# A change to a kernel

A Trainium2 kernel in raw Bass. Each change is traced through the code before it is run; then its result is given, and at the end why.

## The inputs

From the reference program:

~~~python
kernel_name = 'mk_cond_seq_d4_seqx_r4_331e31'
~~~

The reference program's inputs, by name, type and shape:

~~~text
x: float32 [16, 256, 256]
cond_1024: float32 [16, 256]
mask_BxS_bk0: bool [16, 256]
L0_cond_W_mod: float32 [256, 1536]
L0_cond_b_mod: float32 [1536]
L0_cond_W_qkv: float32 [256, 3072]
L0_cond_W_out: float32 [1024, 256]
L0_cond_b_out: float32 [256]
L0_cond_W1: float32 [256, 1024]
L0_cond_b1: float32 [1024]
L0_cond_W2: float32 [1024, 256]
L0_cond_b2: float32 [256]
L1_cond_norm1_w: float32 [256]
L1_cond_film1_w: float32 [256, 512]
L1_cond_film1_b: float32 [512]
L1_cond_q_w: float32 [256, 256]
L1_cond_q_b: float32 [256]
L1_cond_k_w: float32 [256, 256]
L1_cond_k_b: float32 [256]
L1_cond_v_w: float32 [256, 256]
L1_cond_v_b: float32 [256]
L1_cond_proj_w: float32 [256, 256]
L1_cond_proj_b: float32 [256]
L1_cond_norm2_w: float32 [256]
L1_cond_film2_w: float32 [256, 512]
L1_cond_film2_b: float32 [512]
L1_cond_mlp_w1: float32 [256, 1024]
L1_cond_mlp_b1: float32 [1024]
L1_cond_mlp_w2: float32 [1024, 256]
L1_cond_mlp_b2: float32 [256]
L2_cond_qkv_w: float32 [256, 768]
L2_cond_proj_w: float32 [256, 256]
L2_cond_proj_b: float32 [256]
L2_cond_fc1_w: float32 [256, 1024]
L2_cond_fc1_b: float32 [1024]
L2_cond_fc2_w: float32 [1024, 256]
L2_cond_fc2_b: float32 [256]
L2_cond_ada1_w: float32 [256, 256]
L2_cond_ada1_b: float32 [256]
L2_cond_ada2_w: float32 [256, 1536]
L2_cond_ada2_b: float32 [1536]
L3_cond_W_ada: float32 [256, 256]
L3_cond_b_ada: float32 [256]
L3_cond_ln1_g: float32 [256]
L3_cond_ln1_b: float32 [256]
L3_cond_Wqkv: float32 [3072, 256]
L3_cond_qn_g: float32 [64]
L3_cond_qn_b: float32 [64]
L3_cond_kn_g: float32 [64]
L3_cond_kn_b: float32 [64]
L3_cond_Wout: float32 [256, 1024]
L3_cond_mlp_g: float32 [256]
L3_cond_mlp_b: float32 [256]
L3_cond_Wgate: float32 [8, 256]
L3_cond_fc1s: float32 [8, 1024, 256]
L3_cond_b1s: float32 [8, 1024]
L3_cond_fc2s: float32 [8, 256, 1024]
L3_cond_b2s: float32 [8, 256]
~~~

## The kernel

This version passes the check below. Parts that the changes do not touch are left out, as marked.

~~~python
import math
from contextlib import ExitStack, contextmanager
import numpy as np
import concourse.bass as bass
from concourse import mybir
F32 = mybir.dt.float32
F32R = mybir.dt.float32r
U8 = mybir.dt.uint8
U32 = mybir.dt.uint32
I32 = mybir.dt.int32
ALU = mybir.AluOpType
ACT = mybir.ActivationFunctionType
AX = mybir.AxisListType
P = 128
B, N, D = 16, 256, 256
# ... lines 16 to 36 left out
NROW = 3584
# ... lines 38 to 53 left out
def conditioning(nc, t, g):
    with semaphores(nc, g, "c") as sem, ExitStack() as ctx:
# ... lines 56 to 62 left out
        rows_b, raw = sb("rows", [B, NROW]), sb("raw", [B, 1536])
# ... lines 64 to 143 left out
        def _(dve):
# ... lines 145 to 153 left out
            for n in range(3):
                dve.wait_ge(ada_done, n + 1)
                V.tensor_tensor(raw[:, 512 * n:512 * (n + 1)], ada_ps[n][0:B, :], rows_b[:, ab + 512 * n:ab + 512 * (n + 1)],
                                ALU.add).then_inc(raw_done, 1)
            dve.wait_ge(raw_done, 3)
            for half, name in ((0, "L2a"), (1, "L2m")):
                o, at = 768 * half, GATE_AT[name]
                V.scalar_tensor_tensor(gates[:, at, :], raw[:, o + 256:o + 512], 1.0, raw[:, o + 512:o + 768],
                                       ALU.add, ALU.mult).then_inc(gate_done, 1)
                V.tensor_tensor(gates[:, at + 1, :], raw[:, o:o + 256], raw[:, o + 512:o + 768], ALU.mult).then_inc(gate_done, 1)
# ... lines 164 to 194 left out
def home_weights(nc, t, g, nm, stage):
# ... lines 196 to 198 left out
    for k in range(KD):
        at, raw = slice(1024 * k, 1024 * k + 1024), stage[:, k % slots, :]
        pieces.append((t[nm + "_w1"][k * P:(k + 1) * P, :], raw, raw, home[0][:, at], home[1][:, at]))
    for n in range(2):
        at, raw = slice(1024 * n, 1024 * n + 1024), stage[:, (KD + n) % slots, :]
        pieces.append((t[nm + "_w2"][4 * n * P:4 * (n + 1) * P, :].rearrange("(c p) n -> p c n", p=P),
                       raw.rearrange("p (c n) -> p c n", n=D), raw, home[2][:, at], home[3][:, at]))
# ... lines 206 to 210 left out
    def scalar_share(act, n):
        _, _, raw, hi, _ = pieces[n]
        act.wait_ge(landed[n], 16 * (turn + 1))
        nc.scalar.activation(hi, raw, ACT.Copy).then_inc(hi_done, 1)
    def vector_share(dve, n):
        _, _, raw, hi, lo = pieces[n]
        dve.wait_ge(hi_done, 4 * turn + n + 1)
        nc.vector.tensor_tensor(lo, raw, hi.bitcast(F32), ALU.subtract).then_inc(lo_done, 1)
# ... lines 219 to 271 left out
def head256(nc, t, g, nm):
    with semaphores(nc, g, nm) as sem, ExitStack() as ctx:
# ... lines 274 to 279 left out
        raw = sb("raw", [P, 4, KD * D])
# ... lines 281 to 292 left out
        prob, prob_t = sb("prob", [P, TT, N]), sb("prob_t", [P, TT, N])
# ... lines 294 to 304 left out
        s_done, mx_done, nmx_done, p_done, share_done = sem("s_done"), sem("mx_done"), sem("nmx_done"), sem("p"), sem("share_done")
        pt_done, pt_taken, pv_done, ohi_done, olo_done = sem("pt_done"), sem("pt_taken"), sem("pv"), sem("ohi"), sem("olo")
# ... lines 307 to 309 left out
        def _(sp):
            for n, name in enumerate(names):
                sp.dma_start(raw[:, n, :].rearrange("p (k n) -> p k n", n=D),
# ... lines 313 to 320 left out
            def gated_wait(s, val):
                pool.wait_ge(s, val)
                pool.sem_inc(passed, 1)
# ... lines 324 to 341 left out
        def _(act):
# ... lines 343 to 354 left out
            def exponentials(j):
                for qt in range(TT):
                    act.wait_ge(nmx_done, TT * j + qt + 1)
                    A(prob[:, qt, :], s_ps[qt][:, 0:N], ACT.Exp, bias=nmx[:, qt:qt + 1], scale=scale,
                      accum_out=total[:, qt:qt + 1]).then_inc(p_done, 1)
            def body(i, more, more2):
# ... lines 361 to 374 left out
                act.wait_ge(pv_done, i + 1)
# ... lines 376 to 379 left out
            for n in range(4):
                act.wait_ge(w_in[n], 16)
                A(w_hi[:, n, :], raw[:, n, :], ACT.Copy).then_inc(whi_done, 1)
# ... lines 383 to 391 left out
        def _(pe):
# ... lines 393 to 429 left out
            def scores(j, first):
                pe.wait_ge(qklo_done, KD * j + KD)
                if not first:
                    pe.wait_ge(p_done, TT * j)
# ... lines 434 to 438 left out
            def turn_probs(j, first):
# ... lines 440 to 443 left out
                for qt in range(TT):
                    pe.wait_ge(p_done, TT * j + qt + 1)
                    for kt in range(TT):
                        last = nc.tensor.transpose(pt_ps[:, kt * N + qt * P:kt * N + (qt + 1) * P],
                                                   prob[:, qt, kt * P:(kt + 1) * P], g["ident"][:])
                last.then_inc(pt_done, 1)
            def weighted(j, first):
# ... lines 451 to 454 left out
                for c in range(KD):
                    for kt in range(TT):
                        last = mm(o_ps[:, c * N:(c + 1) * N], v[:, kt, c * P:(c + 1) * P], prob_t[:, kt, :],
                                  start=(kt == 0), stop=(kt == TT - 1))
                last.then_inc(pv_done, 1)
# ... lines 460 to 500 left out
        def _(dve):
# ... lines 502 to 543 left out
            def take_values(j, first):
                if not first:
                    dve.wait_ge(pv_done, j)
# ... lines 547 to 549 left out
            def shares(j, first):
                dve.wait_ge(p_done, TT * j + TT)
# ... lines 552 to 599 left out
            for n in range(4):
                dve.wait_ge(whi_done, n + 1)
                V.tensor_tensor(w_lo[:, n, :], raw[:, n, :], w_hi[:, n, :].bitcast(F32), ALU.subtract).then_inc(wlo_done, 1)
# ... lines 603 to 621 left out
def heads64_ahead(nc, t, g, sem):
# ... lines 623 to 625 left out
    means, raw = sb("L3a_means", [P, 8, 8]), g["raw"]
# ... lines 627 to 629 left out
    for half in range(2):
        for name, w in (("L3a_wq", wq), ("L3a_wk", wk)):
            for k in range(KD):
                at = slice(512 * half, 512 * half + 512)
                pieces.append((t[name][k * P:(k + 1) * P, at], raw[:, len(pieces), :], w[0][:, k, at], w[1][:, k, at]))
# ... lines 635 to 662 left out
def heads64(nc, t, g, nm):
    qknorm, gated = nm == "L3a", nm == "L0a"
    U, VP, PAIRS, EPS = 8, 4, 4, 1e-5
    cols = g["cols"]
    col = lambda n: cols[:, COL_AT[n]:COL_AT[n] + 1]
    with semaphores(nc, g, nm) as sem, ExitStack() as ctx:
# ... lines 669 to 674 left out
        v_bank = lambda n: ((turns[3], turns[1]) if qknorm else (turns[0], turns[1]))[n] if n < 2 else ((sum_ps, o_ps) if qknorm else (o_ps, sum_ps))[n - 2]
        qk_bank = lambda c: turns[(c if c < 6 else 2 * c - 5) % 4 if qknorm else c % 4]
        score_bank = lambda u, h: turns[2 + h] if gated and u == 1 else s_ps[h]
        scale_bank = lambda u: turns[(2, 0, 2, 0, 2, 3, 0, 1)[u]]
        if qknorm:
# ... lines 680 to 692 left out
        prob = sb("prob", [P, 4, 2, 512])
# ... lines 694 to 696 left out
        o_hi, o_lo, o32 = sb("o_hi", [P, 2, 512], F32R), sb("o_lo", [P, 2, 512], F32R), sb("o32", [P, 2, 512])
        xm, xn = prob[:, 2, 0, :].rearrange("p (k n) -> p k n", n=N), prob[:, 2, 1, :].rearrange("p (t d) -> p t d", d=D)
        if qknorm:
            raw = g["raw"]
            o_raw = raw[:, PAIRS:U, :]
            sq = prob[:, 0:2, :, :].rearrange("p s h n -> p (s h) n")
            lnv, rstdq = prob[:, 3, 0, :], prob[:, 3, 1, :]
            rq = [sb("rq", [P, 512], F32R)[:], shift[:, 2:4, :, :, :].rearrange("p s h t q -> p (s h t q)")]
            spread_q = sb("spread_q", [P, U * P], F32R)
            eps_col, var_sel = sb("eps_col", [P, 1]), sb("var_sel", [P, 2, 32])
            low_half, sign_q = sb("low_half", [P, 1]), sb("sign_q", [P, 1])
        else:
            o_raw = sb("o_raw", [P, PAIRS, 512])[:]
        if gated:
            gate, y = sb("gate", [P, 2, D]), sb("y", [P, TT, D])
            weights = home_weights(nc, t, g, "L0m", sb("w_stage", [P, 2, 1024])[:])
        landed, v_landed, o_landed = ([sem(f"{x}{n}") for n in range(size)] for x, size in (("landed", 8), ("vland", 2), ("oland", 2)))
        hi_done, lo_done, pre, made, spread_in, spread_done = (sem(x) for x in (
            "hi_done", "lo_done", "pre", "made", "spread_in", "spread_done"))
        wv_hi, wv_done, wo_hi, wo_done, rows_made = (sem(x) for x in ("wv_hi", "wv_done", "wo_hi", "wo_done", "rows_made"))
        stats_done, aggr_done, ve_done, rstd_done, xn_done = (sem(x) for x in ("stats", "aggr", "ve", "rstd", "xn"))
        ln_done, xm_done, xhi_done, xlo_done = sem("ln"), sem("xm"), sem("xhi"), sem("xlo")
        qk_done, qkhi_done, qklo_done, vps_done, v_done = (sem(x) for x in ("qk", "qkhi", "qklo", "vps", "v"))
        s_done, mx_done, shift_done, half_done, st_done, p_done = (sem(x) for x in ("s", "mx", "shift", "half", "st", "p"))
        pv_done, sums_done, o_done = sem("pv"), sem("sums"), sem("o")
        rsum_done, rsum_hi_done, both_done, halves_done = sem("rsum"), sem("rsum_hi"), sem("both"), sem("halves")
        over_done, on_done, ohi_done, olo_done = sem("over"), sem("on"), sem("ohi"), sem("olo")
        out_done, taken, gate_in, xh_done, ep_done = (sem(x) for x in ("out", "taken", "gate_in", "xh", "ep"))
        passed, passed_dve = sem("passed"), sem("passed_dve")
        if qknorm:
            consts = sem("consts")
            raw_done, sq_done, var_done, lnv_done, rstdq_done, rqhi_done, rqlo_done = (
                sem(x) for x in ("raw", "sq", "var", "lnv", "rstdq", "rqhi", "rqlo"))
            scale_done, qn_done, sel_made = sem("scale"), sem("qn"), sem("sel_made")
        pieces = []
        for half in range(2 * gated):
            for j, (name, w) in enumerate((("_wq", wq), ("_wk", wk))):
                for k in range(KD):
                    at = slice(512 * half, 512 * half + 512)
# ... lines 736 to 742 stand in the diff
        SPREADS = 128 + 128 * qknorm
        @block.sync
        def _(sp):
            for n, (src, dst, _, _) in enumerate(pieces):
                sp.dma_start(dst, src).then_inc(landed[n], 16)
            for k in range(KD):
                sp.dma_start(v_stage[k], t[nm + "_wv"][k * P:(k + 1) * P, :]).then_inc(v_landed[k], 16)
            if gated:
                at = GATE_AT[nm]
                for j in range(2):
                    sp.dma_start(gate[:, j, :], t["gate_rows"][at + j, 0, :].partition_broadcast(P)).then_inc(gate_in, 16)
            sp.wait_ge(pre, 1)
            heads = t["spread_" + nm][0:2 * U, :]
            by_sum = heads.rearrange("(r q) n -> q r n", q=4)
            for q in range(4):
                for low in range(2):
                    at_row = 32 * q + PAIRS * low
                    sp.dma_start(spread32[at_row:at_row + PAIRS, :], by_sum[q]).then_inc(spread_in, 16)
            if qknorm:
                by_var = heads.rearrange("(r e h) n -> e r h n", e=4, h=2)
                for low in range(2):
                    for e in range(4):
                        at = 32 * e + 16 * low
                        sp.dma_start(spread_q32[at:at + 4, :], by_var[e].rearrange("r h n -> r h n")).then_inc(spread_in, 16)
            for n in range(2):
                if n:
                    sp.wait_ge(wo_done, 1)
                else:
                    sp.wait_ge(wv_done, 2)
                sp.dma_start(o_stage.rearrange("p (c n) -> p c n", n=D),
                             t[nm + "_wo"][4 * n * P:4 * (n + 1) * P, :].rearrange("(c p) n -> p c n", p=P)).then_inc(o_landed[n], 16)
            if gated:
                with sp.Fori(0, B - 2) as i:
                    sp.wait_ge(ep_done, i + 1)
                    for j in range(2):
                        sp.dma_start(gate[:, j, :], t["gate_rows"][at + j, bass.ds(i + 1, 1), :].squeeze(0).partition_broadcast(P)).then_inc(gate_in, 16)
                sp.wait_ge(qk_done, U * B)
                weights[0](sp, 0)
                weights[0](sp, 1)
                sp.wait_ge(ep_done, B - 1)
                for j in range(2):
                    sp.dma_start(gate[:, j, :], t["gate_rows"][at + j, B - 1, :].partition_broadcast(P)).then_inc(gate_in, 16)
                weights[0](sp, 2)
                weights[0](sp, 3)
            if qknorm:
                sp.wait_ge(qklo_done, U * B)
                sp.dma_start(raw[:, 0:PAIRS, :].rearrange("p (k a) n -> p k (a n)", k=KD),
                             t["moe_w1"].rearrange("e (k p) n -> e p k n", p=P)[0]).then_inc(g["first_w1_in"], 16)
            clear_used(sp, g)
        @block.gpsimd
        def _(pool):
            def gated_wait(s, val):
                pool.wait_ge(s, val)
                pool.sem_inc(passed, 1)
            def token_rstd(i):
                gated_wait(ve_done, i + 1)
                nc.gpsimd.tensor_tensor(rstd[:], ve[:], g["mhalf"][:, 0:TT], ALU.pow).then_inc(rstd_done, 1)
            def tail(j):
                gated_wait(gate_in, 32 * j + 32)
                gated_wait(xn_done, j + 1)
                tiles, row = g["x"][:, bass.ds(j * TT, TT), :], gate[:, 1, :]
                nc.gpsimd.tensor_tensor(tiles, tiles, row.unsqueeze(1).to_broadcast([P, TT, D]), ALU.add).then_inc(xh_done, 1)
            nc.gpsimd.memset(o_raw, 0.0).then_inc(pre, 1)
            token_rstd(0)
            nc.gpsimd.tensor_tensor(neg64[:], g["neg_ident"][:, 0:64], g["neg_ident"][:, 64:128], ALU.add).then_inc(pre, 1)
            nc.gpsimd.memset(sum_sel[:], 0.0).then_inc(made, 1)
            gated_wait(made, 1)
            nc.gpsimd.memset(sum_sel[:, 0, 2 * PAIRS:32], 1.0).then_inc(made, 1)
            for r in range(PAIRS):
                nc.gpsimd.memset(sum_sel[:, r, r:r + 1], 1.0).then_inc(made, 1)
                nc.gpsimd.memset(sum_sel[:, r, PAIRS + r:PAIRS + r + 1], 1.0).then_inc(made, 1)
            for k in range(KD):
                gated_wait(wv_hi, k + 1)
                nc.gpsimd.tensor_tensor(wv[1][:, k, :], v_stage[k], wv[0][:, k, :].bitcast(F32), ALU.subtract).then_inc(wv_done, 1)
            def output_weights():
                for n in range(2):
                    src, cs = o_stage.rearrange("p (c n) -> p c n", n=D), slice(4 * n, 4 * n + 4)
                    gated_wait(o_landed[n], 16)
# ... lines 821 to 830 stand in the diff
                for r in range(2):
                    for at in (2 * r, 16 + 2 * r):
                        nc.gpsimd.tensor_copy(var_sel[:, r, at:at + 2], g["pair_sel"][:, 30:32]).then_inc(sel_made, 1)
                gated_wait(made, 2 + 2 * PAIRS)
                def shift_of(i, u):
                    gated_wait(mx_done, 2 * (U * i + u) + 2)
# ... lines 837 to 847 stand in the diff
                body(0)
                with pool.Fori(1, B - 1) as i:
                    token_rstd(i + 1)
                    body(i)
                body(B - 1)
            else:
                def o_low(j, n):
                    gated_wait(ohi_done, PAIRS * j + n + 1)
                    nc.gpsimd.tensor_tensor(o_lo[:, n % 2, :], o32[:, n % 2, :], o_hi[:, n % 2, :].bitcast(F32), ALU.subtract).then_inc(olo_done, 1)
                def body(i, first=False):
# ... lines 858 to 864 stand in the diff
                gated_wait(wo_done, 2)
                body(0, True)
                with pool.Fori(1, B - 1) as i:
                    token_rstd(i + 1)
                    body(i)
                body(B - 1)
                for n in range(PAIRS):
                    o_low(B - 1, n)
        @block.scalar
        def _(act):
            A = nc.scalar.activation
            def x_hi(i):
                act.wait_ge(xm_done, i + 1)
                A(xt[0][:], xm, ACT.Copy).then_inc(xhi_done, 1)
            def row_high(j):
                act.wait_ge(rsum_done, j + 1)
                A(rsum_hi[:], rsum[:], ACT.Identity, scale=sign[:]).then_inc(rsum_hi_done, 1)
            def o_high(j, n):
                act.wait_ge(on_done, PAIRS * j + n + 1)
                if n >= 2:
                    act.wait_ge(out_done, PAIRS * j + n - 1)
                A(o_hi[:, n % 2, :], o32[:, n % 2, :], ACT.Copy).then_inc(ohi_done, 1)
            def body(i, first, final):
                def qk_high(c):
                    act.wait_ge(qk_done, U * i + c + 1)
                    A(qk_hi[:, c, :], qk_bank(c)[:], ACT.Copy).then_inc(qkhi_done, 1)
                def raw_copy(c):
                    act.wait_ge(qk_done, U * i + c + 1)
                    if c >= PAIRS and not first:
                        act.wait_ge(on_done, PAIRS * (i - 1) + c - PAIRS + 1)
                    A(raw[:, c, 0:N], qk_bank(c)[:, 0:N], ACT.Identity, scale=col("qn_g2"))
                    A(raw[:, c, N:2 * N], qk_bank(c)[:, N:2 * N], ACT.Identity, scale=col("kn_g2")).then_inc(raw_done, 1)
                    if c == 4:
                        act.wait_ge(var_done, 2 * i + 1)
                    elif c == 0 and not first:
                        act.wait_ge(sums_done, i)
                    A(sq[:, c % 4, :], qk_bank(c)[:], ACT.Square).then_inc(sq_done, 1)
                def norm_rows(half):
                    act.wait_ge(var_done, 2 * i + half + 1)
                    if half:
                        act.wait_ge(rqlo_done, 2 * i + 1)
                    elif first:
                        act.wait_ge(wv_done, 2)
                    A(lnv, sum_ps[:], ACT.Ln, bias=eps_col[:], scale=1.0 / 64).then_inc(lnv_done, 1)
                    act.wait_ge(lnv_done, 2 * i + half + 1)
                    A(rstdq, lnv, ACT.Exp, scale=-0.5).then_inc(rstdq_done, 1)
                    act.wait_ge(rstdq_done, 2 * i + half + 1)
                    A(rq[half], rstdq, ACT.Identity, scale=sign_q[:]).then_inc(rqhi_done, 1)
                def qn_high(u):
                    act.wait_ge(qn_done, U * i + u + 1)
                    A(qk_hi[:, u, 0:N], raw[:, u, 0:N], ACT.Identity, bias=col("qn_b2"))
                    A(qk_hi[:, u, N:2 * N], raw[:, u, N:2 * N], ACT.Identity, bias=col("kn_b2")).then_inc(qkhi_done, 1)
                def v_copy(n):
                    tt, c0 = n % 2, 512 * (n // 2)
                    act.wait_ge(vps_done, VP * i + n + 1)
# ... lines 920 to 925 stand in the diff
                    if qknorm:
                        act.wait_ge(qklo_done, U * i + PAIRS + p + 1)
                    A(o_raw[:, p, :], o_ps[:], ACT.Copy).then_inc(o_done, 1)
                for c in range(U):
                    if c == 1 and not first:
                        row_high(i - 1)
                    if qknorm and c >= 3 and c < 7 and not first:
                        o_high(i - 1, c - 3)
                    if qknorm:
                        raw_copy(c)
                        if c == 4:
                            norm_rows(0)
                        if c == 7:
                            qn_high(0)
                            qn_high(1)
                    else:
                        qk_high(c)
                        if c >= 4 and not first:
                            o_high(i - 1, c - 4)
                if qknorm:
                    v_copy(0)
                    norm_rows(1)
                    qn_high(2)
                    v_copy(1)
                    for u in range(3, 6):
                        qn_high(u)
                    v_copy(2)
                else:
                    v_copy(0)
                    v_copy(1)
                for p in range(PAIRS + 1):
                    if p == 1 and not final:
                        act.wait_ge(xlo_done, i + 2)
                    if p < PAIRS:
                        exp(2 * p, 0)
                        exp(2 * p, 1)
                        exp(2 * p + 1, 0)
                        if p:
                            exp(2 * p + 1, 1)
                    if p:
                        output(p - 1)
                    else:
                        v_copy(3 if qknorm else 2)
                        exp(1, 1)
                    if p == 0:
                        if not qknorm:
# ... lines 972 to 974 left out
                        if qknorm:
# ... lines 976 to 980 left out
            if qknorm:
                nc.scalar.preload_act_table_set("natural_log_exp_and_others")
            x_hi(0)
            act.wait_ge(rows_made, 4 if qknorm else 2)
# ... lines 985 to 992 left out
            if qknorm:
# ... lines 994 to 1005 left out
        def _(pe):
            mm = nc.tensor.matmul
            def three(out, lhs, rhs, start, stop):
                mm(out, lhs[0], rhs[0], start=start, stop=False, skip_group_check=True)
                mm(out, lhs[1], rhs[0], start=False, stop=False, skip_group_check=True)
                return mm(out, lhs[0], rhs[1], start=False, stop=stop, skip_group_check=True)
# ... lines 1012 to 1039 left out
            def body(i, first, final):
                def qk(c, j=i):
                    if gated and first and c == 4:
                        pe.wait_ge(lo_done, 8)
                    if c >= 4:
                        pe.wait_ge(sq_done if qknorm else qklo_done, U * j + ((1, 2, 4, 6)[c - 4] if qknorm else c - 3))
# ... lines 1046 to 1051 left out
                def variances(r):
# ... lines 1053 to 1061 left out
                    for e in range(4):
                        last = mm(sum_ps[32 * e:32 * e + 32, :], var_sel[:, r, :], sq[:, e, :],
                                  start=(r == 0), stop=(r == 1), skip_group_check=True)
                    last.then_inc(var_done, 1)
                def values(n):
                    tt, c0 = n % 2, 512 * (n // 2)
                    if n < 2:
                        pe.wait_ge(sq_done if qknorm else qklo_done, U * i + n + (7 if qknorm else 5))
                    elif n == 2 and qknorm:
                        pe.wait_ge(lnv_done, 2 * i + 2)
                    elif n == (3 if qknorm else 2):
# ... lines 1073 to 1094 left out
                def scores(u):
                    if qknorm:
# ... lines 1097 to 1103 left out
                    for qt in range(TT):
                        for h in range(2):
                            last = mm(score_bank(u, h)[:, qt * N:(qt + 1) * N], qk_hi[rows(h), u, qt * P:(qt + 1) * P],
                                      qk_hi[rows(h), u, N:2 * N], start=True, stop=True, skip_group_check=True)
                            if qt == TT - 1:
                                last.then_inc(s_done, 1)
                def scores_t(u):
                    if u >= 2:
                        pe.wait_ge(p_done, 2 * (U * i + u) - 2)
                    elif qknorm:
# ... lines 1114 to 1118 left out
                    if qknorm:
                        pe.wait_ge(qklo_done, U * i + u + 1)
                    for kt in range(TT):
                        ks = slice(N + kt * P, N + (kt + 1) * P)
                        for n, (a, b) in enumerate(((qk_hi, qk_hi), (qk_lo, qk_hi), (qk_hi, qk_lo))):
                            for h in range(2):
                                mm(st_ps[u % 2][h][:, kt * N:(kt + 1) * N], a[rows(h), u, ks], b[rows(h), u, 0:N],
                                   start=(kt == 0 and n == 0), stop=False, skip_group_check=True)
                def subtract(u, h, r):
                    out = st_ps[u % 2][h][:].rearrange("p (k t q) -> p k t q", k=TT, t=TT)[:, :, :, 64 * r:64 * r + 64]
                    diag = shift[rows(r), u % 4, h, :, :].unsqueeze(1).to_broadcast([64, TT, TT, 64])
                    return mm(out, g["ones_r"][rows(r), :], diag, start=False, stop=(r != h), skip_group_check=True)
                def same_rows(u):
                    pe.wait_ge(shift_done, U * i + u + 1)
                    for h in range(2):
                        last = subtract(u, h, h)
                    last.then_inc(half_done, 1)
                def cross_rows(u):
                    pe.wait_ge(half_done, U * i + u + 1)
                    for h in range(2):
                        subtract(u, h, 1 - h).then_inc(st_done, 1)
                def row_part(p):
                    if p + 1 < PAIRS:
                        scores(2 * p + 2)
                    scores_t(2 * p)
                    same_rows(2 * p)
                    scores_t(2 * p + 1)
                    same_rows(2 * p + 1)
                    cross_rows(2 * p)
                    if p + 1 < PAIRS:
                        scores(2 * p + 3)
                    cross_rows(2 * p + 1)
                def column_part(p):
                    if p == 0:
                        pe.wait_ge(v_done, VP * (i + 1))
                    else:
                        pe.wait_ge(o_done, PAIRS * i + p)
                    for u in (2 * p, 2 * p + 1):
                        pe.wait_ge(p_done, 2 * (U * i + u) + 2)
                        for kt in range(TT):
                            for h in range(2):
                                hd = 2 * u + h
                                last = mm(o_ps[rows(h), (u % 2) * N:(u % 2 + 1) * N], v[:, kt, hd * 64:(hd + 1) * 64],
                                          prob[:, u % 4, h, kt * N:(kt + 1) * N], start=(kt == 0), stop=(kt == TT - 1),
                                          skip_group_check=True)
# ... lines 1164 to 1170 stand in the diff
                        for odd in range(2):
# ... lines 1172 to 1179 stand in the diff
                    if not first:
                        over(i - 1, n)
                def last_project(n):
                    if not first:
                        project(i - 1, n)
                def next_norm():
                    if not final:
                        if not first:
                            pe.wait_ge(rsum_done, i)
                        transposes(i + 1)
                pe.wait_ge(xlo_done, i + 1)
                if first:
                    qk(0)
                if qknorm:
                    qk(1)
                    qk(2)
                    last_over(0)
                    qk(3)
                    last_over(1)
                    next_norm()
                    qk(4)
                    last_project(0)
                    variances(0)
                    last_over(2)
                    qk(5)
                    last_over(3)
                    qk(6)
                    qk_scale(0)
                    last_project(1)
                    qk_scale(1)
                    qk(7)
                    qk_scale(2)
                    if first:
                        pe.wait_ge(wv_done, 2)
                    values(0)
                    variances(1)
                    qk_scale(3)
                    scores(0)
                    last_project(2)
                    values(1)
                    scores(1)
                    for u in range(4, U):
                        qk_scale(u)
                    last_project(3)
                    values(2)
                else:
                    qk(1)
                    qk(2)
                    for c in range(3, U):
                        if c >= 4:
                            last_over(c - 4)
                        if c == 4:
                            next_norm()
                        qk(c)
                    last_project(0)
                    if first:
                        pe.wait_ge(wv_done, 2)
                    values(0)
                    last_project(1)
                    scores(0)
                    scores(1)
                    values(1)
                    last_project(2)
                    last_project(3)
                row_part(0)
                if not qknorm:
                    values(2)
# ... lines 1247 to 1255 stand in the diff
                    qk(0, i + 1)
                sums(3, False)
                sums(2, True)
                column_part(3)
            transposes(0)
            pe.wait_ge(pre, 2)
            pe.wait_ge(made, 2 + 2 * PAIRS)
            if gated:
                pe.wait_ge(lo_done, 4)
            body(0, True, False)
            pe.wait_ge(spread_done, 1)
            pe.wait_ge(wo_done, 2)
            with pe.Fori(1, B - 1) as i:
                body(i, False, False)
            body(B - 1, False, True)
            for n in range(PAIRS):
                over(B - 1, n)
                if n >= 2:
                    project(B - 1, n - 2)
            project(B - 1, 2)
            project(B - 1, 3)
        @block.vector
        def _(dve):
            V = nc.vector
            tile = lambda j: g["x"][:, bass.ds(j, 1), :].squeeze(1)
            column = lambda row, i: g["mod"][:, row, bass.ds(i, 1)]
            def moments(j):
                for tt in range(TT):
                    V.bn_stats(stats[:, tt, :], tile(j * TT + tt)).then_inc(stats_done, 1)
            def spreads(j):
                for tt in range(TT):
                    dve.wait_ge(stats_done, TT * j + tt + 1)
                    dve.sem_inc(passed_dve, 1)
                    V.bn_aggr(mv[:, tt, :], stats[:, tt, :]).then_inc(aggr_done, 1)
                dve.wait_ge(aggr_done, TT * (j + 1))
                V.tensor_scalar(ve[:], mv[:, :, 1], EPS, None, ALU.add).then_inc(ve_done, 1)
            def normalise(j):
                dve.wait_ge(rstd_done, j + 1)
                for tt in range(TT):
# ... lines 1295 to 1313 left out
            def over(j, n):
# ... lines 1315 to 1319 left out
                V.tensor_tensor(o32[:, n % 2, :], o_raw[:, n, :], s_ps[n % 2][:], ALU.mult).then_inc(on_done, 1)
            def o_low(j, n):
                dve.wait_ge(ohi_done, PAIRS * j + n + 1)
                V.tensor_tensor(o_lo[:, n % 2, :], o32[:, n % 2, :], o_hi[:, n % 2, :].bitcast(F32), ALU.subtract).then_inc(olo_done, 1)
# ... lines 1324 to 1337 left out
            def body(i, first, final):
# ... lines 1339 to 1341 left out
                def qk_scaled(u):
                    dve.wait_ge(scale_done, U * i + u + 1)
                    V.tensor_tensor(raw[:, u, :], raw[:, u, :], scale_bank(u)[:], ALU.mult).then_inc(qn_done, 1)
                def qn_low(u):
                    dve.wait_ge(qkhi_done, U * i + u + 1)
                    for part, name in ((0, "qn_b2"), (1, "kn_b2")):
                        at = slice(part * N, part * N + N)
                        ins = V.scalar_tensor_tensor(qk_lo[:, u, at], raw[:, u, at], col(name), qk_hi[:, u, at].bitcast(F32),
                                                     ALU.add, ALU.subtract)
                    ins.then_inc(qklo_done, 1)
                def maxes(u):
                    if u >= 2 or not first:
                        dve.wait_ge(shift_done, U * i + u - 1)
                    for h in range(2):
                        dve.wait_ge(s_done, 2 * (U * i + u) + h + 1)
                        V.tensor_reduce(mx[:, u % 2, h, :], score_bank(u, h)[:].rearrange("p (t n) -> p t n", t=TT), AX.X, ALU.max).then_inc(mx_done, 1)
                    if not qknorm:
                        dve.wait_ge(mx_done, 2 * (U * i + u) + 2)
                        V.tensor_tensor(shift[:, u % 4, :, :, :], neg64[:].unsqueeze(1).unsqueeze(1).to_broadcast([P, 2, TT, 64]),
                                        mx[:, u % 2, :, :].unsqueeze(3).to_broadcast([P, 2, TT, 64]), ALU.mult).then_inc(shift_done, 1)
                def rq_low(half):
                    dve.wait_ge(rqhi_done, 2 * i + half + 1)
                    V.scalar_tensor_tensor(rq[half], rstdq, low_half[:], rq[half].bitcast(F32), ALU.mult, ALU.add).then_inc(rqlo_done, 1)
                def last_over(n):
                    if not first:
                        over(i - 1, n)
                def last_o_low(n):
                    if qknorm and not first:
                        o_low(i - 1, n)
                if not first:
                    reciprocals(i - 1)
                if not final:
                    moments(i + 1)
                    if not qknorm:
                        spreads(i + 1)
                if not qknorm:
                    qk_low(0)
                if not first:
                    row_both(i - 1)
                if qknorm and not final:
                    spreads(i + 1)
                if not final:
                    normalise(i + 1)
                if qknorm:
                    last_over(0)
                    last_over(1)
                    last_o_low(0)
                    if not final:
                        modulate(i + 1)
                    last_over(2)
                    last_o_low(1)
                    last_over(3)
                    rq_low(0)
# ... lines 1395 to 1405 stand in the diff
                    for u in range(4, U):
                        qk_scaled(u)
                else:
                    qk_low(1)
                    qk_low(2)
                    if not final:
                        modulate(i + 1)
                    qk_low(3)
                    last_over(0)
                    qk_low(4)
                    last_over(1)
                    last_o_low(0)
                    qk_low(5)
                    last_over(2)
                    last_o_low(1)
                    qk_low(6)
                    last_over(3)
                    last_o_low(2)
                    qk_low(7)
                    maxes(0)
                    last_o_low(3)
                    maxes(1)
                for p in range(PAIRS):
                    if p + 1 < PAIRS:
                        maxes(2 * p + 2)
                    if p == 1 and not final:
                        x_low(i + 1)
                    if p == 0 and not first:
                        take(i - 1)
                    if qknorm and p < 3:
                        qn_low(2 * p + 2)
                    if p + 1 < PAIRS:
                        maxes(2 * p + 3)
                    if qknorm and p < 3:
                        qn_low(2 * p + 3)
                    if p == 1 and gated and not first:
                        add(i - 1)
                    if gated and final:
                        for n in {1: (0,), 2: (1,), 3: (2, 3)}.get(p, ()):
                            weights[2](dve, n)
            if qknorm:
# ... lines 1447 to 1450 left out
            if qknorm:
# ... lines 1452 to 1472 left out
            for n in range(PAIRS):
                over(B - 1, n)
                if qknorm:
# ... lines 1476 to 1480 left out
    nm, U = "L2a", 4
# ... lines 1482 to 1568 left out
def heads16(nc, t, g):
    nm, U, PIECES, EPS, VW = "L2a", 4, 2, 1e-5, 512
    with semaphores(nc, g, nm) as sem, ExitStack() as ctx:
# ... lines 1572 to 1583 left out
        prob = sb("prob", [P, 4, 512])
        o_raw, o32 = sb("o_raw", [P, PIECES, 512]), sb("o32", [P, PIECES, 512])
# ... lines 1586 to 1592 left out
        s_done, mx_done, mxt_done, shift_done, st_done, p_done = (sem(x) for x in ("s", "mx", "mxt", "shift", "st", "p"))
        pv_done, o_done, sums_done = sem("pv"), sem("o"), sem("sums")
# ... lines 1595 to 1619 left out
            def gated_wait(s, val):
                pool.wait_ge(s, val)
                pool.sem_inc(passed, 1)
# ... lines 1623 to 1662 left out
        def _(act):
# ... lines 1664 to 1670 left out
            def o_high(j, n):
                act.wait_ge(on_done, PIECES * j + n + 1)
                A(o_hi[:, n, :], o32[:, n, :], ACT.Copy).then_inc(ohi_done, 1)
# ... lines 1674 to 1676 left out
            def body(i, first, final):
                for u in range(U):
                    for w in (2 * u, 2 * u + 1):
                        for h in range(2):
                            act.wait_ge(st_done, 4 * U * i + 2 * w + h + 1)
                            A(prob[:, 2 * (w % 2) + h, :], st_ps[w % 2][h][:], ACT.Exp, scale=0.25).then_inc(p_done, 1)
# ... lines 1683 to 1694 left out
                    if u % 2:
                        act.wait_ge(pv_done, PIECES * i + u // 2 + 1)
                        A(o_raw[:, u // 2, :], o_ps[:], ACT.Copy).then_inc(o_done, 1)
# ... lines 1698 to 1710 left out
        def _(pe):
            mm = lambda *a, **k: nc.tensor.matmul(*a, skip_group_check=True, **k)
# ... lines 1713 to 1723 left out
            def gather_sums(j):
                pe.wait_ge(o_done, PIECES * (j + 1))
                for u in range(U):
                    last = mm(x_ps[32 * u:32 * u + 32, N:2 * N], sum_sel[:], o_raw[:, u // 2, (u % 2) * N:(u % 2 + 1) * N],
# ... lines 1728 to 1764 left out
            def body(i, first, final):
                def scores_t(u, pairs):
                    for kt in range(TT):
                        ks = slice(N + kt * P, N + (kt + 1) * P)
                        for n, (a, b) in enumerate(((qk_hi, qk_hi), (qk_lo, qk_hi), (qk_hi, qk_lo))):
                            for w in pairs:
                                for h in range(2):
                                    last = mm(st_ps[w][h][:, kt * N:(kt + 1) * N], a[rows(w, h), u, ks], b[rows(w, h), u, 0:N],
                                              start=(kt == 0 and n == 0), stop=(n == 2))
                                    if kt == TT - 1 and n == 2:
# ... lines 1775 to 1781 left out
                def weighted(u):
                    for kt in range(TT):
                        for h in range(4):
                            last = mm(o_ps[32 * h:32 * h + 32, (u % 2) * N:(u % 2 + 1) * N], v[:, kt, 4 * u + h, :],
                                      prob[:, h, kt * N:(kt + 1) * N], start=(kt == 0), stop=(kt == TT - 1))
                    if u % 2:
                        last.then_inc(pv_done, 1)
                for u in range(U):
# ... lines 1790 to 1811 left out
                    if u == 0:
                        pe.wait_ge(p_done, 4 * slot + 2)
                        values()
                    if u == 0 or not final:
                        pe.wait_ge(p_done, 4 * slot + 1)
# ... lines 1817 to 1824 left out
                    if u == 1 and not first:
                        pe.wait_ge(p_done, 4 * slot + 3)
# ... lines 1827 to 1831 left out
                    if u == 0 and not final:
                        pe.wait_ge(p_done, 4 * slot + 3)
                        transposes(i + 1)
                    if u == 2 and not first:
                        pe.wait_ge(p_done, 4 * slot + 4)
                        project(i - 1, 0)
                        project(i - 1, 1)
                    pe.wait_ge(p_done, 4 * slot + 4)
# ... lines 1840 to 1869 left out
        def _(dve):
# ... lines 1871 to 1881 left out
            def over(j, n):
                dve.wait_ge(over_done, PIECES * j + n + 1)
                V.tensor_tensor(o32[:, n, :], o_raw[:, n, :], over_ps[n][:], ALU.mult).then_inc(on_done, 1)
            def o_low(j, n):
                dve.wait_ge(ohi_done, PIECES * j + n + 1)
                V.tensor_tensor(o_lo[:, n, :], o32[:, n, :], o_hi[:, n, :].bitcast(F32), ALU.subtract).then_inc(olo_done, 1)
# ... lines 1888 to 2018 left out
            def gated_wait(s, val):
                pool.wait_ge(s, val)
                pool.sem_inc(passed, 1)
# ... lines 2022 to 2203 left out
def route(nc, t, g, out, moe):
    with semaphores(nc, g, "r") as sem, ExitStack() as ctx:
# ... lines 2206 to 2304 left out
        def _(pe):
            mm = lambda *a, **k: nc.tensor.matmul(*a, skip_group_check=True, **k)
# ... lines 2307 to 2553 left out
            def gated_wait(s, val):
                pool.wait_ge(s, val)
                pool.sem_inc(passed, 1)
# ... lines 2557 to 2778 left out
def program(nc, t, out, stop=None):
    with ExitStack() as ctx:
# ... lines 2781 to 2789 left out
        g.update(home=[sb(f"home{j}", [P, 2048], F32R) for j in range(4)], home_in=[sem(f"home_in{n}") for n in range(4)],
                 home_hi=sem("home_hi"), home_lo=sem("home_lo"))
# ... lines 2792 to 2799 left out
        for name, phase in phases:
            if name == "L2m":
                g.update(raw=sb("raw", [P, 8, 512]), first_w1_in=sem("first_w1_in"))
# ... lines 2803 to 2812 left out
        moe = {"stage1": g["raw"][:, 0:4, :].rearrange("p (k a) n -> p k (a n)", k=KD),
               "stage2": g["raw"][:, 4:8, :].rearrange("p c (m n) -> p (c m) n", n=D), "w1_in": g["first_w1_in"],
# ... lines 2815 to 2909 left out
~~~

## The check

Each version is built for the chip and then run in the instruction-level simulator with its race detector on. The run must end, and the outputs must be finite and agree with the reference within bounds. A version can fail by a data race, a semaphore race, a deadlock, NaN or inf, wrong values, a read of memory that it has not written, or a refusal by the build. The simulator fills memory that was never written with NaN and refuses most reads of bytes that still belong to an earlier tile.

## Change 1, to the kernel above

~~~diff
--- before.py
+++ after.py
@@ -736,7 +736,7 @@
                     pieces.append((t[nm + name][k * P:(k + 1) * P, at], v[:, j, 512 * k:512 * k + 512] if half else prob[:, j, k, :],
                                    w[0][:, k, at], w[1][:, k, at]))
         o_stage = o32[:].rearrange("p a n -> p (a n)")
-        half_sums = o32[:].rearrange("p a (h n) -> p a h n", h=2)
+        half_sums = [buf.rearrange("p a (h n) -> p a h n", h=2) for buf in (o32[:], raw[:, 0:2, :] if qknorm else o_raw[:, 2:4, :])]
         v_stage = [prob[:, 3, :, :].rearrange("p h n -> p (h n)"), o_stage]
         block = ctx.enter_context(nc.Block())
         spread32, spread_q32 = (o_raw[:, 2 * j:2 * j + 2, :].rearrange("p c n -> p (c n)") for j in range(2))
@@ -821,10 +821,12 @@
                     nc.gpsimd.tensor_copy(wo[0][:, cs, :], src).then_inc(wo_hi, 1)
                     gated_wait(wo_hi, n + 1)
                     nc.gpsimd.tensor_tensor(wo[1][:, cs, :], src, wo[0][:, cs, :].bitcast(F32), ALU.subtract).then_inc(wo_done, 1)
-            def halves(i, p):
-                gated_wait(pv_done, PAIRS * i + p + 1)
-                both = prob[:, 2 * p % 4:2 * p % 4 + 2, :, :]
-                nc.gpsimd.tensor_tensor(half_sums, both[:, :, :, 0:N], both[:, :, :, N:2 * N], ALU.add).then_inc(halves_done, 1)
+            def half(i, u):
+                gated_wait(p_done, 2 * (U * i + u) + 2)
+                if u == 4:
+                    gated_wait(pv_done, PAIRS * i + 2)
+                nc.gpsimd.tensor_tensor(half_sums[u // 2 % 2][:, u % 2, :, :], prob[:, u % 4, :, 0:N], prob[:, u % 4, :, N:2 * N],
+                                        ALU.add).then_inc(halves_done, 1)
             if qknorm:
                 nc.gpsimd.memset(var_sel[:], 0.0).then_inc(sel_made, 1)
                 gated_wait(sel_made, 1)
@@ -837,11 +839,13 @@
                     nc.gpsimd.tensor_tensor(shift[:, u % 4, :, :, :], neg64[:].unsqueeze(1).unsqueeze(1).to_broadcast([P, 2, TT, 64]),
                                             mx[:, u % 2, :, :].unsqueeze(3).to_broadcast([P, 2, TT, 64]), ALU.mult).then_inc(shift_done, 1)
                 def body(i):
-                    for u in range(6):
+                    for u in range(4):
                         shift_of(i, u)
-                    shift_of(i, 6)
-                    shift_of(i, 7)
-                    halves(i, 2)
+                    for u in range(4):
+                        half(i, u)
+                        shift_of(i, 4 + u)
+                    half(i, 4)
+                    half(i, 5)
                 token_rstd(1)
                 output_weights()
                 gated_wait(wo_done, 2)
@@ -858,7 +862,8 @@
                     if not first:
                         for n in range(PAIRS):
                             o_low(i - 1, n)
-                    halves(i, 2)
+                    for u in range(6):
+                        half(i, u)
                     tail(i)
                 token_rstd(1)
                 output_weights()
@@ -920,6 +925,8 @@
                     A(v[:, tt, c0:c0 + 512], v_bank(n)[:], ACT.Copy).then_inc(v_done, 1)
                 def exp(u, h):
                     act.wait_ge(st_done, 2 * (U * i + u) + h + 1)
+                    if u >= 4 and h == 0:
+                        act.wait_ge(halves_done, 6 * i + u - 3)
                     A(prob[:, u % 4, h, :], st_ps[u % 2][h][:], ACT.Exp, scale=64 ** -0.5).then_inc(p_done, 1)
                 def output(p):
                     act.wait_ge(pv_done, PAIRS * i + p + 1)
@@ -1164,7 +1171,7 @@
                     last.then_inc(pv_done, 1)
                 def sums(p, halved):
                     if halved:
-                        pe.wait_ge(halves_done, i + 1)
+                        pe.wait_ge(halves_done, 6 * i + 2 * p + 2)
                     else:
                         pe.wait_ge(p_done, 2 * (U * i + 2 * p) + 4)
                     for kt in range(1 if halved else TT):
@@ -1172,8 +1179,8 @@
                             for h in range(2):
                                 at = 64 * odd + 32 * h
                                 last = mm(sum_ps[at:at + 32, 0:N], sum_sel[:, p, :],
-                                          half_sums[:, odd, h, :] if halved else prob[:, (2 * p + odd) % 4, h, kt * N:(kt + 1) * N],
-                                          start=(p == 0 and kt == 0), stop=(p == 2), skip_group_check=True)
+                                          half_sums[p % 2][:, odd, h, :] if halved else prob[:, (2 * p + odd) % 4, h, kt * N:(kt + 1) * N],
+                                          start=(p == 0), stop=(p == 2), skip_group_check=True)
                     if p == 2:
                         last.then_inc(sums_done, 1)
                 def last_over(n):
@@ -1247,9 +1254,9 @@
                 values(3)
                 for p in range(1, PAIRS):
                     row_part(p)
+                    if p >= 2:
+                        sums(p - 2, True)
                     column_part(p - 1)
-                    if p < 3:
-                        sums(p - 1, False)
                 if not final:
                     pe.wait_ge(xlo_done, i + 2)
                     pe.wait_ge(p_done, 2 * (U * i + 6) + 1)
@@ -1395,11 +1402,11 @@
                     last_o_low(2)
                     qk_scaled(0)
                     last_o_low(3)
+                    qk_scaled(1)
+                    qk_scaled(2)
                     qn_low(0)
-                    qk_scaled(1)
+                    qk_scaled(3)
                     qn_low(1)
-                    qk_scaled(2)
-                    qk_scaled(3)
                     maxes(0)
                     rq_low(1)
                     maxes(1)
~~~

### Trace

1. The diff, in order:
   - `half_sums` becomes two buffers: `o32`, and `raw[:, 0:2, :]` (L3a) or `o_raw[:, 2:4, :]` (L0a).
   - Pool `halves` becomes `half(i, u)`, which waits on `p_done` and, for u=4, on `pv_done`. It increments `halves_done` six times a block.
   - The L3a pool body interleaves `half` with `shift_of`; the L0a pool body runs six halves before `tail`.
   - `exp` gains a `halves_done` wait for u>=4.
   - `sums` waits for `6 * i + 2 * p + 2`, reads `half_sums[p % 2]`, and has `start=(p == 0)`.
   - PE runs `sums(p - 2, True)` before `column_part(p - 1)`.
   - DVE reorders `qk_scaled` and `qn_low`.

2. Counts. Each block adds 6 to `halves_done`. `sums(0)` waits 6i+2 (halves 0 and 1), `sums(1)` waits 6i+4, and `sums(2)` waits 6i+6. For i=0 these are 2, 4, 6; for i=7 they are 44, 46, 48; for i=15 they are 92, 94, 96. `exp(4)` waits 6i+1, `exp(7)` 6i+4: each waits for the half that reads slot u-4. The counts agree.

3. `start`. With p=0 always halved, kt has only the value 0, and each of the four quadrants gets one start matmul. PE order is sums 0, 1, 3, 2, with stop at 2. The Trainium skill's PSUM page says that such a start clears written bits per bank and quadrant, so these four groups do not disturb each other. `sum_ps` is also a value bank (n=2 in L3a, n=3 in L0a). `column_part(0)` waits `v_done` for all four copies at p=1, before `sums(0)` at p=2. Closed.

4. Is `half_sums[0]` rewritten at u=4 while `sums(0)` reads it? `gated_wait(pv_done, PAIRS * i + 2)` needs `column_part(1)`, which PE issues after `sums(0, True)`. Matmuls complete in order. Closed; u=5 follows the same wait on the pool queue.

5. Does `half(i, 0)` hit `o32` while the previous block's output is still using it? `p_done` for u=0 follows `st_done` for u=0, issued by PE after `last_project(3)`. The project operands are `o_hi` and `o_lo`, made by the last readers of `o32`; the project waits themselves are in unprinted lines. In L0a the pool itself runs `o_low` first. No printed line opens a fault here. For block 0, `gated_wait(wo_done, 2)` puts the staged weights behind it.

6. L0a second buffer, `o_raw[:, 2:4]`. Half 2 waits for `exp(2)`, long after DVE's `last_over(3)`, which precedes `maxes(0)` in DVE order. `output(2)` overwrites `o_raw[:, 2]` only after `pv_done` 4i+3, and `column_part(2)` is issued after `sums(1, True)` at p=3. Closed in both directions.

7. L3a second buffer, `raw[:, 0:2]`, inside the block. `half(i, 2)` waits for `exp(2)`, which needs `scores_t(2)`, whose wait is `qklo_done` U*i+3. So `qn_low(0)` and `qn_low(1)` have read `raw[:, 0]` and `raw[:, 1]`. The next `raw_copy(0)` waits for `qk(0, i + 1)`, issued by PE after `sums(1, True)`. Middle blocks close.

8. Does anything else write `raw[:, 0:2]`? The sync queue does:
   `sp.wait_ge(qklo_done, U * B)`, then `sp.dma_start(raw[:, 0:PAIRS, :]..., t["moe_w1"]...)`.
   With U=8 and B=16 the wait is 128, met by `qn_low(7)` of block 15. Before the change, that was the last use of rows 0:4. The diff leaves this wait as it was.

9. Last block, i=15. DVE runs `qn_low(7)` at p=2, after `maxes(7)`, whose scores are issued inside PE's `row_part(2)`. After that PE runs `sums(0, True)`, `column_part(1)`, then `row_part(3)`. That begins with `scores_t(6)` and includes `scores_t(7)`, which waits `pe.wait_ge(qklo_done, U * i + u + 1)` = 128. Only then does `sums(1, True)` run, reading `half_sums[1]`, which is `raw[:, 0:2, :]`. So the read is always after the same value 128 that releases the DMA.

10. Could any wait keep the DMA behind that read? Its only printed wait is `qklo_done`; the preceding sync work is the `o_stage` loads, finished early. The DMA carries only an increment of `first_w1_in`, and `sums(1)` waits `halves_done` 94 without reference to it. The DMA page of the Trainium skill says that a DMA copy's data lands when its engines finish, with only the full completion count as proof. The matmul reads and the DMA writes therefore overlap unordered. `half(15, 3)` also writes `raw[:, 1]` on pool, gated only by `p_done`, so its write has no order with the DMA either.

11. Deadlock check in L3a. `half(i, 0)` needs `exp(0)`, which needs shifts 0 and 1 at most. `half(i, 3)` needs `exp(3)`, with shifts up to 3 already made before any half. `exp(4)` needs half 0, and shift 4 follows half 0 directly. Half 4 comes after shift 7 and needs `pv_done` 4i+2. No cycle appears. In L0a, `exp(4)` depends on the pool passing `tail(i - 1)`. That wants `gate_in` 32i, which follows `ep_done` i-1 from earlier work, so no cycle is visible.

12. DVE reorder. `qk_scaled(1)` and `qk_scaled(2)` wait `scale_done` for scales that PE issues before `values(0)`. `qk_scaled(3)` now precedes `qn_low(1)`, and its scale is issued before `scores(0)`. The waits inside `qk_scale` are unprinted; nothing shown closes a loop.

13. Weighing. Prologue, middle blocks and the L0a buffer hold by queue order and waits. The L3a tail does not: the expert-weight DMA into `raw[:, 0:4]` is released at `qklo_done` 128 while `raw[:, 0:2]` still serves as the half-sum buffer. This holds on every schedule, since the read itself requires 128 first. Wrong values could follow as well, but the race detector should report the unordered accesses first.

Verdict before the run: it fails with a data race (chance of passing: 4 in 100).

### Result

The version failed with a data race.

~~~text
RaceCondition: Single-core race (core 0)
WRITE(raw) without proper synchronization with prior op WRITE(raw) which is Pool instruction #732, but this WRITE is only synchronized with Pool instructions through #731. The current op is SDMA packets on HWDGE queue of SP (qSPDynamicHW) engines 0,1,2,3,4,5,6,7,8,9,10,11,12,13,14,15 (#227 on engine 0).
Prior Instruction I-8978 :  PL TensorTensor out=[dt.float32@raw_set:[[4096, 128], [1, 512]]] in=[dt.float32@L3a_prob_set+2048:[[4096, 128], [512, 2], [1, 256]], dt.float32@L3a_prob_set+2304:[[4096, 128], [512, 2], [1, 256]]] op=AluOpType.add  update:S[L3a_halves]++1
Current Instruction I-8724 :  SP DMACopy wait:S[L3a_qklo]>=128 out=[dt.float32@raw_set:[[4096, 128], [1024, 2], [1, 1024]]] in=[dt.float32@in_moe_w1_set:[[1024, 128], [131072, 2], [1, 1024]]] queue=qSPDynamicHW mode=Copy oob_is_err=True cce_op=AluOpType.bypass single_packet=False ant_dge_precooked=True  update:S[first_w1_in]+=16
~~~

## Trying a fix

Step 10 found this fault. The WRITE by Pool #732 at `raw+0`, reading `L3a_prob+2048`, is `half(15, 2)`, twin of the named `half(15, 3)`; `L3a_qklo>=128` covers Pool only through #731. The DMA must also wait for `sums_done` B, which follows `sums(1, True)` and both writes.

~~~diff
--- before.py
+++ after.py
@@ -787,4 +787,5 @@
             if qknorm:
                 sp.wait_ge(qklo_done, U * B)
+                sp.wait_ge(sums_done, B)
                 sp.dma_start(raw[:, 0:PAIRS, :].rearrange("p (k a) n -> p k (a n)", k=KD),
                              t["moe_w1"].rearrange("e (k p) n -> e p k n", p=P)[0]).then_inc(g["first_w1_in"], 16)
~~~

`sums_done` rises once a block, so B is its final count. In block 15, PE reaches it after `halves_done` 94 and 96 and after `sums(1, True)`, covering both Pool writes and the matmul reads. The old wait still covers `qn_low`. No printed line inside this phase waits for `first_w1_in`, so a cycle is unlikely. The remaining risk is a fault in a later phase or wrong values that this race hid. Chance of passing: 88 in 100.

The patched version passed the check.

The run confirms that `sp.wait_ge(sums_done, B)` removes the race and exposes no second fault; the patched version was not run on a chip. It cures the fault with more order than needed. The wait also holds the DMA behind `sums(3, False)` and `sums(2, True)`, which read `prob` and `o32`, so that possible overlap is given up. The whole change stays, and no other printed place needs mending.

## Why change 1 failed

The deciding rule is that a DMA's write must be ordered after every earlier access to the bytes it overwrites; the message reports a breach against an earlier write.

Before the change, half sums went only into `o32`. Rows 0:4 of `raw` were last read by `qn_low(3)`, which precedes `qn_low(7)` on DVE, so the old wait sufficed.

A chip would be exposed too (not run): the Trainium skill's page "Trainium Architecture — The Big Picture" calls unsynchronised concurrent access to the same memory a real hazard.

The trace in hindsight. The trace's verdict was right. Steps 8 to 10 decided it. The message shows the Pool write of `half(i, 2)`; step 10 named `half(15, 3)`, which is equally open and which the patched version also covers.

Step 8 is false in "that was the last use of rows 0:4": `qn_low(7)` reads row 7, and rows 0:4 were last read by `qn_low(3)`, earlier on the same engine.

Step 5 rested on unprinted project waits, and step 12 left the waits inside `qk_scale` open. The patched version keeps those parts, so in the simulator its pass settles both doubts, along with the deadlock question of step 11.

To carry over. When a scratch buffer moves into memory that a later phase prefetches into, check that the prefetch DMA's release wait covers the last new write and the last new read in the final block.
